# A change to a kernel

A Trainium2 kernel in Tile. Each change is traced through the code before it is run; then its result is given, and at the end why.

## The kernel

This version passes the check below.

~~~python
from contextlib import ExitStack
import concourse.bass as bass
import concourse.tile as tile
from concourse import mybir
from concourse.masks import make_identity
from concourse._compat import with_exitstack
F32 = mybir.dt.float32
AF = mybir.ActivationFunctionType
ALU = mybir.AluOpType
AX = mybir.AxisListType
P = 128
B = 32
NB = P // B
EPS = 1e-5
NEG_BIG = 1e10
SLOPE = 0.2
TINY = 1e-37
G = 2
STEP = 22.4
FILL = 11.0
LEAD = 5 * (STEP - FILL)
IO = 13
class Order:
    def __init__(self):
        self.todo = []
    def at(self, place, fn, *args):
        self.todo.append((place, len(self.todo), fn, args))
    def issue(self):
        for _, _, fn, args in sorted(self.todo, key=lambda t: t[:2]):
            fn(*args)
@with_exitstack
def gat_then_hypergraph_kernel(
    ctx: ExitStack,
    tc: tile.TileContext,
    x: bass.AP,
    adj: bass.AP,
    w0: bass.AP,
    b0: bass.AP,
    a_self: bass.AP,
    a_neigh: bass.AP,
    w1t: bass.AP,
    b1: bass.AP,
    gamma: bass.AP,
    beta: bass.AP,
    w2t: bass.AP,
    b2: bass.AP,
    out: bass.AP,
):
    nc = tc.nc
    N, C, F = x.shape
    H, _, U = w0.shape
    DH = w1t.shape[1]
    KF = F // P
    KH = DH // P
    HB = H // 2
    FB = HB * U
    QH = H // 4
    E = 2 * HB
    U1 = U + 1
    const = ctx.enter_context(tc.tile_pool(name="const", bufs=1))
    io = ctx.enter_context(tc.tile_pool(name="io", bufs=IO))
    wk = ctx.enter_context(tc.tile_pool(name="wk", bufs=2))
    dr = ctx.enter_context(tc.tile_pool(name="dr", bufs=2, space=bass.MemoryType.DRAM))
    gp = ctx.enter_context(tc.tile_pool(name="gp", bufs=2))
    sm = ctx.enter_context(tc.tile_pool(name="sm", bufs=4))
    ps = ctx.enter_context(tc.tile_pool(name="ps", bufs=4, space=bass.MemoryType.PSUM))
    pa = ctx.enter_context(tc.tile_pool(name="pa", bufs=1, space=bass.MemoryType.PSUM))
    ctx.enter_context(tc.manual_schedule())
    def psum(name):
        return ps.tile([P, 512], F32, tag="ps", name=name)
    def psum4(name):
        return pa.tile([P, 4, 512], F32, tag="pa", name=name)
    ident = const.tile([P, P], F32, name="ident")
    make_identity(nc, ident)
    neghalf = const.tile([P, 1], F32, name="neghalf")
    nc.gpsimd.memset(neghalf, -0.5)
    S = [dict() for _ in range(N)]
    SP = [dict() for _ in range(N // G)]
    def load_x(n):
        S[n]["xt"] = io.tile([P, F], F32, tag="xt", name=f"xt_{n}")
        nc.sync.dma_start(S[n]["xt"], x[n])
    def load_adj(g):
        s = SP[g]
        s["at"] = gp.tile([P, G, P], F32, tag="at", name=f"at_{g}")
        nc.sync.dma_start(s["at"], adj[g * G : (g + 1) * G].rearrange("n c e -> c n e"))
        s["w"] = gp.tile([P, G, P], F32, tag="w", name=f"w_{g}")
        nc.sync.dma_start(s["w"], adj[g * G : (g + 1) * G, 0, :].partition_broadcast(P))
    load_x(0)
    ROWS = (a_self, a_neigh, b0, b1, b2)
    rows = const.tile([1, 4 * F + DH], F32, name="rows")
    gb = const.tile([2 * KH, P], F32, name="gb")
    at_row = 0
    row_of = []
    for v in ROWS:
        flat = v.rearrange("h u -> (h u)") if len(v.shape) == 2 else v
        width = flat.shape[0]
        nc.scalar.dma_start(rows[:, at_row : at_row + width], flat.unsqueeze(0))
        row_of.append(at_row)
        at_row += width
    nc.scalar.dma_start(gb[0:KH], gamma.rearrange("(k p) -> k p", p=P))
    nc.scalar.dma_start(gb[KH : 2 * KH], beta.rearrange("(k p) -> k p", p=P))
    load_adj(0)
    w0_sb = const.tile([P, KF, 2, FB + E], F32, name="w0_sb")
    w1_sb = const.tile([P, KF, DH], F32, name="w1_sb")
    w2_sb = const.tile([P, KH, F], F32, name="w2_sb")
    def load_w0(k):
        for b in range(2):
            nc.sync.dma_start(
                w0_sb[:, k, b, 0:FB].rearrange("p (h u) -> p h u", h=HB),
                w0[b * HB : (b + 1) * HB, k * P : (k + 1) * P, :].rearrange(
                    "h p u -> p h u"
                ),
            )
    def load_w1():
        nc.sync.dma_start(w1_sb, w1t.rearrange("(k p) h -> p k h", p=P))
    def load_w2():
        nc.sync.dma_start(w2_sb, w2t.rearrange("(k p) o -> p k o", p=P))
    ones = const.tile([1, P], F32, name="ones")
    nc.vector.memset(ones, 1.0)
    b0_bc = const.tile([P, F], F32, name="b0_bc")
    b1_bc = const.tile([P, DH], F32, name="b1_bc")
    b2_bc = const.tile([P, F], F32, name="b2_bc")
    bw_bc = const.tile([P, F], F32, name="bw_bc")
    gbT = const.tile([P, 2 * KH], F32, name="gbT")
    gmean = const.tile([P, KH], F32, name="gmean")
    a_bc = [psum(f"a_bc_{t}") for t in range(2)]
    an_bc = wk.tile([P, F], F32, tag="h1", name="an_bc")
    def spread(out, at):
        nc.tensor.matmul(out, ones, rows[:, at : at + F], start=True, stop=True)
    def score_rows():
        for t in range(2):
            spread(a_bc[t], row_of[t])
        nc.scalar.copy(an_bc, a_bc[1])
    def score_weights(k):
        for t in range(2):
            prod = wk.tile([P, 2, FB], F32, tag=("v", "zT")[t], name=f"prod_{t}_{k}")
            (nc.vector, nc.gpsimd)[t].tensor_tensor(
                prod,
                w0_sb[:, k, :, 0:FB],
                (a_bc[0], an_bc)[t].rearrange("p (b c) -> p b c", b=2),
                ALU.mult,
            )
            nc.vector.tensor_reduce(
                w0_sb[:, k, :, FB + t * HB : FB + (t + 1) * HB],
                prod.rearrange("p b (h u) -> p b h u", u=U),
                AX.X,
                ALU.add,
            )
    def bias_rows(i, out):
        for q in range(out.shape[1] // F):
            t = psum(f"bias_{i}_{q}")
            spread(t, row_of[i] + q * F)
            nc.scalar.copy(out[:, q * F : (q + 1) * F], t)
    def turn_gb():
        t = psum("gb_ps")
        nc.tensor.transpose(t[:, 0 : 2 * KH], gb, ident[0 : 2 * KH, 0 : 2 * KH])
        nc.vector.tensor_copy(gbT, t[:, 0 : 2 * KH])
        nc.vector.tensor_scalar(gmean, gbT[:, 0:KH], 1.0 / DH, None, ALU.mult)
    EW = P + QH
    pads = []
    for i in range(2):
        pad = const.tile([P, 2 * EW], F32, name=f"pad_{i}")
        nc.vector.memset(pad, 0.0)
        nc.vector.memset(
            pad[:, 0:P].rearrange("p (q y) -> p q y", y=32)[:, :, QH : 2 * QH], 1.0
        )
        nc.vector.memset(
            pad[:, P : 2 * P].rearrange("p (q y) -> p q y", y=32)[:, :, 0:QH], 1.0
        )
        pads.append(pad)
    dh = const.tile([P, QH], F32, name="dh")
    iq = ident.rearrange("p (q y) -> p q y", y=32)
    for j in range(QH):
        nc.vector.tensor_reduce(
            dh[:, j : j + 1], iq[:, :, j : 2 * QH : QH], AX.XY, ALU.add
        )
    diag = const.tile([P, QH, P], F32, name="diag")
    nc.vector.tensor_copy(diag, dh.unsqueeze(2).to_broadcast([P, QH, P]))
    NF = 4
    feats = []
    for i in range(NF):
        t = const.tile([P, H, U1], F32, name=f"feats_{i}")
        nc.gpsimd.memset(t[:, :, U : U + 1], 1.0)
        feats.append(t)
    sw = {}
    def second_rows(key, ks):
        if 0 in ks:
            sw[key] = psum(f"{key}_ps")
        col = gbT[:, KH : 2 * KH] if key == "bw" else gmean
        for k in ks:
            nc.tensor.matmul(
                sw[key],
                col[:, k : k + 1].to_broadcast([P, P]),
                w2_sb[:, k],
                start=(k == 0),
                stop=(k == KH - 1),
            )
    def second_weights():
        nc.scalar.copy(bw_bc, sw["bw"])
        for k in range(KH):
            nc.vector.scalar_tensor_tensor(
                w2_sb[:, k], w2_sb[:, k], gbT[:, k : k + 1], sw["cm"], ALU.mult, ALU.subtract
            )
    def norm_stats(n, key, pieces):
        st = sm.tile([P, len(pieces), 6], F32, tag="st", name=f"st_{key}{n}")
        for j, piece in enumerate(pieces):
            nc.vector.bn_stats(st[:, j, :], piece)
        S[n]["st" + key] = st
    def norm_rstd(n, key):
        mv = sm.tile([P, 2], F32, tag="mv", name=f"mv_{key}{n}")
        nc.vector.bn_aggr(mv, S[n].pop("st" + key))
        ve = sm.tile([P, 1], F32, tag="ve", name=f"ve_{key}{n}")
        nc.gpsimd.tensor_scalar(ve, mv[:, 1:2], EPS, None, ALU.add)
        rstd = sm.tile([P, 1], F32, tag="rstd" + key, name=f"rstd_{key}{n}")
        nc.gpsimd.tensor_tensor(rstd, ve, neghalf, ALU.pow)
        S[n]["mv" + key], S[n]["rstd" + key] = mv, rstd
    def norm_relu(n, key, out, xt):
        mv, rstd = S[n].pop("mv" + key), S[n].pop("rstd" + key)
        nmr = sm.tile([P, 1], F32, tag="nmr" + key, name=f"nmr_{key}{n}")
        nc.gpsimd.tensor_scalar(nmr, mv[:, 0:1], -1.0, rstd, ALU.mult, ALU.mult)
        nc.scalar.activation(out, xt, AF.Relu, bias=nmr, scale=rstd)
    def send(n, key, rows, k):
        d = dr.tile([P, NB, k * B], F32, tag=key + "d", name=f"{key}d_{n}")
        S[n][key + "d"] = d
        nc.sync.dma_start(d, rows.rearrange("p b k y -> p b (k y)"))
    def fetch(n, key, k):
        d = S[n].pop(key + "d")
        m = wk.tile(
            [P, NB, k * B], F32, tag=key + "m", name=f"{key}m_{n}", bufs=1 + (key == "p")
        )
        S[n][key + "m"] = m
        for b in range(NB):
            nc.sync.dma_start(
                m[b * B : (b + 1) * B], d[:, b, :].rearrange("(a x) r -> x a r", x=B)
            )
    def turn(n, key, k, tag, bufs=2):
        S[n][tag] = wk.tile([P, k, P], F32, tag=tag, name=f"{tag}_{n}", bufs=bufs)
        nc.vector.transpose(
            S[n][tag].rearrange("p k (a x) -> p k a x", x=B),
            S[n].pop(key + "m").rearrange("p a (k y) -> p k a y", y=B),
        )
    def adj_masks(g):
        s = SP[g]
        s["neg"] = gp.tile([P, G, P], F32, tag="neg", name=f"neg_{g}")
        nc.gpsimd.tensor_scalar(s["neg"], s["at"], 1.0, NEG_BIG, ALU.subtract, ALU.mult)
        s["hm"] = gp.tile([P, G, P], F32, tag="hm", name=f"hm_{g}")
        nc.vector.tensor_scalar(s["hm"], s["at"], 0.0, None, ALU.not_equal)
        hw = s.pop("w")
        nc.vector.tensor_tensor(hw, s["hm"], hw, ALU.mult)
        deg = sm.tile([P, G], F32, tag="deg", name=f"deg_{g}")
        nc.vector.tensor_reduce(deg, hw, AX.X, ALU.add)
        pos = sm.tile([P, G], F32, tag="pos", name=f"pos_{g}")
        nc.vector.tensor_scalar(pos, deg, 0.0, None, ALU.is_gt)
        nc.vector.tensor_scalar(deg, deg, TINY, None, ALU.max)
        nc.vector.reciprocal(deg, deg)
        s["dn"] = gp.tile([P, G], F32, tag="dn", name=f"dn_{g}", bufs=8)
        nc.vector.tensor_tensor(s["dn"], deg, pos, ALU.mult)
    def adj_turn(g):
        s = SP[g]
        s["a_ps"] = psum(f"a_{g}")
        hm = s.pop("hm")
        for i in range(G):
            nc.tensor.transpose(s["a_ps"][:, i * P : (i + 1) * P], hm[:, i, :], ident)
    def adj_weigh(g):
        s = SP[g]
        a_v = s.pop("a_ps")[:, : G * P].rearrange("p (g c) -> p g c", g=G)
        s["hmT"] = gp.tile([P, G, P], F32, tag="hmT", name=f"hmT_{g}")
        nc.scalar.copy(s["hmT"], a_v)
        be = sm.tile([P, G], F32, tag="be", name=f"be_{g}")
        nc.vector.tensor_reduce(be, s["hmT"], AX.X, ALU.add)
        nc.vector.tensor_scalar(be, be, 1.0, None, ALU.max)
        nc.vector.reciprocal(be, be)
        s["hmb"] = gp.tile([P, G, P], F32, tag="hmb", name=f"hmb_{g}")
        for i in range(G):
            nc.vector.tensor_scalar(
                s["hmb"][:, i, :], s["hmT"][:, i, :], be[:, i : i + 1], None, ALU.mult
            )
    def adj_square(g):
        s = SP[g]
        s["k_ps"] = psum(f"k_{g}")
        hmT, hmb = s.pop("hmT"), s.pop("hmb")
        for i in range(G):
            nc.tensor.matmul(
                s["k_ps"][:, i * P : (i + 1) * P],
                hmT[:, i, :],
                hmb[:, i, :],
                start=True,
                stop=True,
            )
    def adj_keep(g):
        s = SP[g]
        s["kk"] = gp.tile([P, G, P], F32, tag="kk", name=f"kk_{g}", bufs=6)
        nc.scalar.copy(
            s["kk"].rearrange("p g c -> p (g c)"), s.pop("k_ps")[:, : G * P]
        )
    def relu_x(n):
        s = S[n]
        s["xn"] = wk.tile([P, NB, KF, B], F32, tag="xn", name=f"xn_{n}")
        norm_relu(
            n,
            "a",
            s["xn"].rearrange("p b k y -> p k b y"),
            s["xt"].rearrange("p (k b y) -> p k b y", k=KF, y=B),
        )
    def features(n):
        s = S[n]
        s["f"] = psum4(f"f_{n}")
        hT = s.pop("hT")
        for k in range(KF):
            for b in range(2):
                nc.tensor.matmul(
                    s["f"][:, b, 0 : FB + E],
                    hT[:, k, :],
                    w0_sb[:, k, b, :],
                    start=(k == 0),
                    stop=(k == KF - 1),
                )
    def keep_features(n):
        s = S[n]
        f = s.pop("f")
        pad = pads[n % 2]
        for t in range(2):
            nc.vector.tensor_copy(
                pad[:, t * EW : t * EW + P]
                .rearrange("p (b q y) -> p b q y", b=2, y=32)[:, :, :, 0:QH],
                f[:, 0:2, FB + t * HB : FB + (t + 1) * HB].rearrange(
                    "p b (q j) -> p b q j", j=QH
                ),
            )
        nc.vector.tensor_tensor(
            feats[n % NF].rearrange("p (b h) u -> p b h u", b=2)[:, :, :, 0:U],
            f[:, 0:2, 0:FB].rearrange("p b (h u) -> p b h u", u=U),
            b0_bc.rearrange("p (b h u) -> p b h u", b=2, u=U),
            ALU.add,
        )
    def turn_e(n):
        s = S[n]
        s["eT"] = psum(f"eT_{n}")
        pad = pads[n % 2]
        for t in range(2):
            nc.tensor.transpose(
                s["eT"][:, t * P : (t + 1) * P], pad[:, t * P : (t + 1) * P], ident
            )
    def keep_e(n):
        s = S[n]
        eT = s.pop("eT")
        s["lt"] = wk.tile([P, P], F32, tag="lt", bufs=1, name=f"lt_{n}")
        nc.scalar.copy(s["lt"], eT[:, 0:P])
        s["rt"] = wk.tile([P, QH, P], F32, tag="rt", bufs=1, name=f"rt_{n}")
        nc.vector.tensor_tensor(
            s["rt"], diag, eT[:, P : 2 * P].unsqueeze(1).to_broadcast([P, QH, P]), ALU.mult
        )
    def scores(n):
        s = S[n]
        s["d"] = psum4(f"d_{n}")
        lt, rt = s.pop("lt"), s.pop("rt")
        for q in range(4):
            rows = slice(32 * q, 32 * q + 2 * QH)
            nc.tensor.matmul(
                s["d"][:, q, 0 : QH * P],
                lt[rows, :],
                rt[rows].rearrange("k h j -> k (h j)"),
                start=True,
                stop=True,
            )
    def leaky(n):
        s = S[n]
        d = s.pop("d")[:, :, 0 : QH * P]
        s["sc"] = wk.tile([P, H, P], F32, tag="sc", name=f"sc_{n}")
        part = s["sc"].rearrange("p (q h) j -> p q (h j)", q=4)
        nc.scalar.mul(part, d, SLOPE)
        s["dp"] = d, part
    def leaky_max(n):
        d, part = S[n].pop("dp")
        nc.vector.tensor_tensor(part, d, part, ALU.max)
    def mask(n):
        s = S[n]
        neg = SP[n // G]["neg"][:, n % G : n % G + 1, :]
        nc.gpsimd.tensor_tensor(s["sc"], s["sc"], neg.to_broadcast([P, H, P]), ALU.add)
    def row_max(n):
        s = S[n]
        s["nmx"] = sm.tile([P, H], F32, tag="nmx", name=f"nmx_{n}")
        nc.vector.tensor_reduce(s["nmx"], s["sc"], AX.X, ALU.max, negate=True)
    def exps(n):
        s = S[n]
        nmx, sc = s.pop("nmx"), s.pop("sc")
        s["pp"] = wk.tile([P, NB, H, B], F32, tag="pp", name=f"pp_{n}")
        for h in range(H):
            nc.scalar.activation(
                s["pp"][:, :, h, :],
                sc[:, h, :].rearrange("p (b y) -> p b y", y=B),
                AF.Exp,
                bias=nmx[:, h : h + 1],
            )
    def attend(n):
        s = S[n]
        s["av"] = psum4(f"av_{n}")
        pT = s.pop("pT")
        for h in range(H):
            b, j = divmod(h, HB)
            nc.tensor.matmul(
                s["av"][:, b, j * U1 : (j + 1) * U1],
                pT[:, h, :],
                feats[n % NF][:, h, :],
                start=True,
                stop=True,
            )
    def add_attention(n):
        s = S[n]
        av = s.pop("av")[:, 0:2, 0 : HB * U1].rearrange("p b (h u) -> p b h u", u=U1)
        rsum = sm.tile([P, 2, HB], F32, tag="rsum", name=f"rsum_{n}")
        nc.vector.reciprocal(rsum, av[:, :, :, U])
        o = wk.tile([P, 2, HB, U], F32, tag="o", name=f"o_{n}", bufs=1)
        for b in range(2):
            nc.vector.scalar_tensor_tensor(
                o[:, b],
                av[:, b, :, 0:U],
                0.0,
                rsum[:, b, :].unsqueeze(2).to_broadcast([P, HB, U]),
                ALU.max,
                ALU.mult,
            )
        nc.gpsimd.tensor_tensor(
            s["xt"], s["xt"], o.rearrange("p b h u -> p (b h u)"), ALU.add
        )
    def relu_h(n):
        s = S[n]
        s["h1"] = wk.tile([P, F], F32, tag="h1", name=f"h1_{n}")
        norm_relu(n, "b", s["h1"], s["xt"])
    def first_conv(n):
        s = S[n]
        s["z"] = psum(f"z_{n}")
        for k in range(KF):
            nc.tensor.matmul(
                s["z"][:, k * P : (k + 1) * P],
                s["h1"][:, k * P : (k + 1) * P],
                SP[n // G]["kk"][:, n % G, :],
                start=True,
                stop=True,
            )
    def keep_z(n):
        s = S[n]
        s["zT"] = wk.tile([P, KF, P], F32, tag="zT", name=f"zT_{n}")
        nc.scalar.copy(s["zT"].rearrange("p k c -> p (k c)"), s.pop("z"))
    def residual(n):
        s = S[n]
        nc.gpsimd.tensor_tensor(s["xt"], s["xt"], s["h1"], ALU.add)
        nc.gpsimd.tensor_tensor(s["xt"], s["xt"], b2_bc, ALU.add)
    def hidden(n, q, part):
        s = S[n]
        if part == 0:
            s[f"u{q}"] = psum(f"u_{n}_{q}")
        for k in range(part * KF // 2, (part + 1) * KF // 2):
            nc.tensor.matmul(
                s[f"u{q}"],
                s["zT"][:, k, :],
                w1_sb[:, k, q * 512 : (q + 1) * 512],
                start=(k == 0),
                stop=(k == KF - 1),
            )
    def keep_hidden(n, q):
        s = S[n]
        cols = slice(q * 512, (q + 1) * 512)
        if q == 0:
            s["r"] = wk.tile([P, NB, KH, B], F32, tag="r", name=f"r_{n}")
        a = wk.tile([P, 512], F32, tag="a", name=f"a_{n}_{q}")
        nc.vector.scalar_tensor_tensor(
            a,
            s.pop(f"u{q}"),
            SP[n // G]["dn"][:, n % G : n % G + 1],
            b1_bc[:, cols],
            ALU.mult,
            ALU.add,
        )
        nc.scalar.activation(
            s["r"][:, :, q * 4 : (q + 1) * 4, :].rearrange("p b k y -> p k b y"),
            a.rearrange("p (k b y) -> p k b y", k=4, y=B),
            AF.Relu,
        )
    def outward(n, ks):
        s = S[n]
        if 0 in ks:
            s["vp"] = psum(f"v_{n}")
        for k in ks:
            nc.tensor.matmul(
                s["vp"],
                s["rT"][:, k, :],
                w2_sb[:, k, :],
                start=(k == 0),
                stop=(k == KH - 1),
            )
    def keep_v(n):
        s = S[n]
        s["v"] = wk.tile([P, F], F32, tag="v", name=f"v_{n}")
        s.pop("mvc")
        nc.vector.scalar_tensor_tensor(
            s["v"], s.pop("vp"), s.pop("rstdc"), bw_bc, ALU.mult, ALU.add
        )
    def second_conv(n):
        s = S[n]
        s["y"] = psum(f"y_{n}")
        nc.tensor.matmul(
            s["y"], SP[n // G]["kk"][:, n % G, :], s.pop("v"), start=True, stop=True
        )
    def finish(n):
        s = S[n]
        nc.vector.scalar_tensor_tensor(
            s["xt"],
            s.pop("y"),
            SP[n // G]["dn"][:, n % G : n % G + 1],
            s["xt"],
            ALU.mult,
            ALU.add,
        )
        nc.sync.dma_start(out[n], s.pop("xt"))
    order = Order()
    order.at(-30, score_rows)
    for k in range(KF):
        order.at(-40 + k, load_w0, k)
        order.at(-12 + k, score_weights, k)
    order.at(-12, bias_rows, 2, b0_bc)
    order.at(-11.5, turn_gb)
    order.at(-6, load_w1)
    order.at(9.5, bias_rows, 3, b1_bc)
    order.at(9.6, bias_rows, 4, b2_bc)
    order.at(9.7, load_w2)
    order.at(30.1, second_rows, "bw", range(4))
    order.at(34.1, second_rows, "bw", range(4, KH))
    order.at(38.1, second_rows, "cm", range(4))
    order.at(42.1, second_rows, "cm", range(4, KH))
    order.at(46, second_weights)
    for n in range(N):
        t = max(n * FILL, n * STEP - LEAD)
        if n % G == 0:
            g = n // G
            if g:
                order.at(t - 41, load_adj, g)
            order.at(t - 19.2, adj_masks, g)
            order.at(t - 10.8, adj_turn, g)
            order.at(t - 10.4, adj_weigh, g)
            order.at(t + 11.6, adj_square, g)
            order.at(t + 12.1, adj_keep, g)
        if n > 0:
            order.at(t - 34, load_x, n)
        order.at(t - 22, lambda n: norm_stats(n, "a", [S[n]["xt"]]), n)
        order.at(t - 21.5, norm_rstd, n, "a")
        order.at(t - 15.3, relu_x, n)
        order.at(t - 14.3, lambda n: send(n, "x", S[n].pop("xn"), KF), n)
        order.at(t - 11.3, lambda n: fetch(n, "x", KF), n)
        order.at(t - 4.6, lambda n: turn(n, "x", KF, "hT"), n)
        order.at(t, features, n)
        order.at(t + 3.6, keep_features, n)
        order.at(t + 6.2, turn_e, n)
        order.at(t + 6.5, keep_e, n)
        order.at(t + 8.2, scores, n)
        order.at(t + 8.9, leaky, n)
        order.at(t + 10.0, leaky_max, n)
        order.at(t + 11.3, mask, n)
        order.at(t + 13.7, row_max, n)
        order.at(t + 15.0, exps, n)
        order.at(t + 17.7, lambda n: send(n, "p", S[n].pop("pp"), H), n)
        order.at(t + 20.6, lambda n: fetch(n, "p", H), n)
        t += STEP
        order.at(t + 8.4, lambda n: turn(n, "p", H, "pT"), n)
        order.at(t + 15, attend, n)
        order.at(t + 16.7, add_attention, n)
        order.at(t + 19.4, lambda n: norm_stats(n, "b", [S[n]["xt"]]), n)
        order.at(t + 20.2, norm_rstd, n, "b")
        order.at(t + 21.3, relu_h, n)
        t += STEP
        order.at(t - 0.2, residual, n)
        order.at(t + 3.6, first_conv, n)
        order.at(t + 4.5, keep_z, n)
        order.at(t + 6.4, hidden, n, 0, 0)
        order.at(t + 8.8, hidden, n, 0, 1)
        order.at(t + 10.5, keep_hidden, n, 0)
        order.at(t + 12.0, hidden, n, 1, 0)
        order.at(t + 13.5, hidden, n, 1, 1)
        order.at(t + 15.2, keep_hidden, n, 1)
        order.at(t + 18.4, lambda n: send(n, "r", S[n]["r"], KH), n)
        order.at(
            t + 17.1,
            lambda n: norm_stats(
                n,
                "c",
                [
                    S[n]["r"][:, q * 2 : (q + 1) * 2].rearrange("p b k y -> p (b k y)")
                    for q in range(2)
                ],
            ),
            n,
        )
        order.at(t + 18, norm_rstd, n, "c")
        order.at(t + 21.5, lambda n: fetch(n, "r", KH), n)
        t += STEP
        order.at(t + 14.6, lambda n: turn(n, "r", KH, "rT", 3), n)
        order.at(t + 17, outward, n, range(6))
        t += STEP
        order.at(t + 4.4, outward, n, range(6, KH))
        order.at(t + 7.2, keep_v, n)
        order.at(t + 11.0, second_conv, n)
        order.at(t + 12.0, finish, n)
    order.issue()
def kernel(**inputs):
    import numpy as np
    import concourse.bacc as bacc
    from concourse.bass_utils import run_bass_kernel_spmd
    nc = bacc.Bacc("TRN2", target_bir_lowering=False, num_devices=1)
    given = [
        ("x", inputs["x"]),
        ("adj", inputs["adj"]),
        ("w0", inputs["L0_gnn_W"]),
        ("b0", inputs["L0_gnn_b"]),
        ("a_self", inputs["L0_gnn_a_self"]),
        ("a_neigh", inputs["L0_gnn_a_neigh"]),
        ("w1t", np.asarray(inputs["L1_gnn_W1"]).T),
        ("b1", inputs["L1_gnn_b1"]),
        ("gamma", inputs["L1_gnn_gamma"]),
        ("beta", inputs["L1_gnn_beta"]),
        ("w2t", np.asarray(inputs["L1_gnn_W2"]).T),
        ("b2", inputs["L1_gnn_b2"]),
    ]
    arrays, args = {}, []
    for name, a in given:
        a = np.ascontiguousarray(a)
        arrays[f"in_{name}"] = a
        args.append(
            nc.dram_tensor(
                f"in_{name}", a.shape, mybir.dt.from_np(a.dtype), kind="ExternalInput"
            ).ap()
        )
    out = nc.dram_tensor("out_0", arrays["in_x"].shape, F32, kind="ExternalOutput").ap()
    with tile.TileContext(nc) as tc:
        gat_then_hypergraph_kernel(tc, *args, out)
    r = run_bass_kernel_spmd(nc, [arrays], core_ids=[0])
    return r.results[0]["out_0"]
~~~

## The check

Each version is built for the chip and then run in the instruction-level simulator with its race detector on. The run must end, and the outputs must be finite and agree with the reference within bounds. A version can fail by a data race, a semaphore race, a deadlock, NaN or inf, wrong values, a read of memory that it has not written, or a refusal by the build. The simulator fills memory that was never written with NaN and refuses most reads of bytes that still belong to an earlier tile. Tile gives a tile its slot at its first write; tiles of one tag take their slots in the order in which the code first writes them, while other ready work may be reordered; a deadlock over slots is found when the kernel is built.

## Change 1, to the kernel above

~~~diff
--- before.py
+++ after.py
@@ -20,6 +20,7 @@
 FILL = 11.0
 LEAD = 5 * (STEP - FILL)
 IO = 13
+DIRECT = 4
 class Order:
     def __init__(self):
         self.todo = []
@@ -183,11 +184,10 @@
         nc.gpsimd.memset(t[:, :, U : U + 1], 1.0)
         feats.append(t)
     sw = {}
-    def second_rows(key, ks):
-        if 0 in ks:
-            sw[key] = psum(f"{key}_ps")
+    def second_rows(key):
+        sw[key] = psum(f"{key}_ps")
         col = gbT[:, KH : 2 * KH] if key == "bw" else gmean
-        for k in ks:
+        for k in range(KH):
             nc.tensor.matmul(
                 sw[key],
                 col[:, k : k + 1].to_broadcast([P, P]),
@@ -195,8 +195,9 @@
                 start=(k == 0),
                 stop=(k == KH - 1),
             )
+        if key == "bw":
+            nc.scalar.copy(bw_bc, sw["bw"])
     def second_weights():
-        nc.scalar.copy(bw_bc, sw["bw"])
         for k in range(KH):
             nc.vector.scalar_tensor_tensor(
                 w2_sb[:, k], w2_sb[:, k], gbT[:, k : k + 1], sw["cm"], ALU.mult, ALU.subtract
@@ -219,11 +220,20 @@
         nmr = sm.tile([P, 1], F32, tag="nmr" + key, name=f"nmr_{key}{n}")
         nc.gpsimd.tensor_scalar(nmr, mv[:, 0:1], -1.0, rstd, ALU.mult, ALU.mult)
         nc.scalar.activation(out, xt, AF.Relu, bias=nmr, scale=rstd)
+    def blocks(n, rows):
+        if n < DIRECT:
+            return rows.rearrange("p (k b y) -> p k b y", b=NB, y=B)
+        return rows.rearrange("p (b k y) -> p k b y", b=NB, y=B)
     def send(n, key, rows, k):
+        S[n][key + "r"] = rows
+        if n < DIRECT:
+            return
         d = dr.tile([P, NB, k * B], F32, tag=key + "d", name=f"{key}d_{n}")
         S[n][key + "d"] = d
-        nc.sync.dma_start(d, rows.rearrange("p b k y -> p b (k y)"))
+        nc.sync.dma_start(d, rows.rearrange("p (b c) -> p b c", b=NB))
     def fetch(n, key, k):
+        if n < DIRECT:
+            return
         d = S[n].pop(key + "d")
         m = wk.tile(
             [P, NB, k * B], F32, tag=key + "m", name=f"{key}m_{n}", bufs=1 + (key == "p")
@@ -234,7 +244,20 @@
                 m[b * B : (b + 1) * B], d[:, b, :].rearrange("(a x) r -> x a r", x=B)
             )
     def turn(n, key, k, tag, bufs=2):
+        rows = S[n].pop(key + "r")
         S[n][tag] = wk.tile([P, k, P], F32, tag=tag, name=f"{tag}_{n}", bufs=bufs)
+        if n < DIRECT:
+            for q in range(k // 4):
+                t = psum(f"{key}t_{n}_{q}")
+                for j in range(4):
+                    at = (q * 4 + j) * P
+                    nc.tensor.transpose(t[:, j * P : (j + 1) * P], rows[:, at : at + P], ident)
+                half = S[n][tag][:, q * 4 : (q + 1) * 4, :].rearrange("p k c -> p (k c)")
+                if q:
+                    nc.scalar.copy(half, t)
+                else:
+                    nc.vector.tensor_copy(half, t)
+            return
         nc.vector.transpose(
             S[n][tag].rearrange("p k (a x) -> p k a x", x=B),
             S[n].pop(key + "m").rearrange("p a (k y) -> p k a y", y=B),
@@ -295,11 +318,11 @@
         )
     def relu_x(n):
         s = S[n]
-        s["xn"] = wk.tile([P, NB, KF, B], F32, tag="xn", name=f"xn_{n}")
+        s["xn"] = wk.tile([P, F], F32, tag="xn", name=f"xn_{n}")
         norm_relu(
             n,
             "a",
-            s["xn"].rearrange("p b k y -> p k b y"),
+            blocks(n, s["xn"]),
             s["xt"].rearrange("p (k b y) -> p k b y", k=KF, y=B),
         )
     def features(n):
@@ -384,10 +407,10 @@
     def exps(n):
         s = S[n]
         nmx, sc = s.pop("nmx"), s.pop("sc")
-        s["pp"] = wk.tile([P, NB, H, B], F32, tag="pp", name=f"pp_{n}")
+        s["pp"] = wk.tile([P, H * P], F32, tag="pp", name=f"pp_{n}")
         for h in range(H):
             nc.scalar.activation(
-                s["pp"][:, :, h, :],
+                blocks(n, s["pp"])[:, h],
                 sc[:, h, :].rearrange("p (b y) -> p b y", y=B),
                 AF.Exp,
                 bias=nmx[:, h : h + 1],
@@ -462,7 +485,7 @@
         s = S[n]
         cols = slice(q * 512, (q + 1) * 512)
         if q == 0:
-            s["r"] = wk.tile([P, NB, KH, B], F32, tag="r", name=f"r_{n}")
+            s["r"] = wk.tile([P, DH], F32, tag="r", name=f"r_{n}")
         a = wk.tile([P, 512], F32, tag="a", name=f"a_{n}_{q}")
         nc.vector.scalar_tensor_tensor(
             a,
@@ -473,7 +496,7 @@
             ALU.add,
         )
         nc.scalar.activation(
-            s["r"][:, :, q * 4 : (q + 1) * 4, :].rearrange("p b k y -> p k b y"),
+            blocks(n, s["r"])[:, q * 4 : (q + 1) * 4],
             a.rearrange("p (k b y) -> p k b y", k=4, y=B),
             AF.Relu,
         )
@@ -520,15 +543,13 @@
         order.at(-12 + k, score_weights, k)
     order.at(-12, bias_rows, 2, b0_bc)
     order.at(-11.5, turn_gb)
-    order.at(-6, load_w1)
+    order.at(2, load_w1)
     order.at(9.5, bias_rows, 3, b1_bc)
     order.at(9.6, bias_rows, 4, b2_bc)
-    order.at(9.7, load_w2)
-    order.at(30.1, second_rows, "bw", range(4))
-    order.at(34.1, second_rows, "bw", range(4, KH))
-    order.at(38.1, second_rows, "cm", range(4))
-    order.at(42.1, second_rows, "cm", range(4, KH))
-    order.at(46, second_weights)
+    order.at(24, load_w2)
+    order.at(50.1, second_rows, "bw")
+    order.at(58.1, second_rows, "cm")
+    order.at(59, second_weights)
     for n in range(N):
         t = max(n * FILL, n * STEP - LEAD)
         if n % G == 0:
@@ -583,10 +604,7 @@
             lambda n: norm_stats(
                 n,
                 "c",
-                [
-                    S[n]["r"][:, q * 2 : (q + 1) * 2].rearrange("p b k y -> p (b k y)")
-                    for q in range(2)
-                ],
+                [S[n]["r"][:, q * 512 : (q + 1) * 512] for q in range(2)],
             ),
             n,
         )
~~~

### Trace

1. The diff, hunk by hunk.
- `DIRECT = 4`: a new constant that splits trips n = 0..3 from the rest.
- `second_rows(key)`: all KH matmuls in one call, one `ps` bank. The `bw` copy to `bw_bc` moves here from `second_weights`.
- `blocks`, `send`, `fetch`, `turn`: for n < 4 there is no DRAM trip. `turn` does PE transposes into k//4 new `ps` tiles, copied out by DVE (q = 0) and ACT (q = 1).
- `xn`, `pp`, `r` become flat tiles under the same tags (`wk`, 2 slots). Writers go through `blocks`.
- `load_w1` moves to 2, `load_w2` to 24, the row sums to 50.1 and 58.1, `second_weights` to 59.
- `norm_stats` "c" takes contiguous halves of `r`.

2. Shapes. F = 512 gives KF = 4, and the two 512-wide halves give DH = 1024, KH = 8. H is a multiple of 4. For n < 4, `"p (k b y) -> p k b y"` is plain column order, so `rows[:, at : at + P]` is chunk k, and its transpose puts feature on partitions and node on columns. The old path gave m[(b x), a, (k y)], whose 32x32 turn yields the same layout. For n >= 4, `"p (b k y)"` matches the old tile byte for byte. Each half of `r` is 512 values, and their joint mean and variance do not depend on order. Values agree.

3. Names. `send` sets "xr", "pr", "rr"; `turn` pops them. None collides with "r", "rd" or "rstdc". The ACT and DVE may read PSUM, and the transposes are fp32 into one 2 KiB bank. Legal.

4. Is anything moved past its reader? `load_w1` at 2 precedes the first `hidden` at 44.8 + 6.4 = 51.2. `load_w2` at 24 precedes 50.1. Both sums read raw `w2_sb` before 59. The first `outward` is at 67.2 + 17 = 84.2, and `bw_bc` is read at 96.8. Closed.

5. Trip times from `t = max(n * FILL, n * STEP - LEAD)`, LEAD = 57: t0..t5 = 0, 11, 22, 33, 44, 55; t6 = 77.4; t7 = 99.8.

6. Do `xn` and `pp` still fit two slots? Their last reader for n < 4 is now the PE in `turn`. `xn` lives t-15.3 to t-4.6, 10.7 against a spacing of 11. `pp` lives t+15 to t+30.8, 15.8, so at most two are live. Closed by `bufs=2`.

7. Does `r` fit? First write is `keep_hidden(n, 0)` at t+55.3. Before, the last reader was the send at t+63.2. Now it is `turn(n, "r", ...)` at t+67.2+14.6 = t+81.8, a life of 26.5. r_0 is 55.3 to 81.8, r_1 66.3 to 92.8, r_2 77.3 on, r_3 88.3 on. Three are wanted at once with two slots. So ACT, at `keep_hidden(2, 0)`, must stop until the PE transposes r_0, and at `keep_hidden(3, 0)` until it transposes r_1. Such an overlap alone is no cycle, since `rm` in the old code (one slot, 66.3 to 81.8, next fetch 77.3) also waited across engines. The question is whether PE can reach those transposes with ACT stopped.

8. First stop, r_2 at 77.3. PE goes on with `features(6)` 77.4, `hidden(2, 1)` 78.8 and 80.3, `attend(4)` and `first_conv(3)` 81.4, `turn` 81.8. `first_conv(3)` needs `relu_h(3)`, ACT at 76.7, already past. `attend(4)` needs the `pa` slot of f_6, freed by DVE `keep_features` at 81.0. `ps` tiles open: u_2_1 and z_3, then the two transposed halves: exactly 4 slots, since u_2_0 is freed by DVE at 77.3. PE gets through and r_0 is released.

9. Second stop, r_3 at 88.3: ACT waits for r_1's transposes on PE at 92.8. Open `ps` tiles in PE order:
- v_0, opened by `outward(0, range(6))` at 84.2, freed by `keep_v(0)` at 96.8, after PE work at 94.0;
- k_3, opened by `adj_square(3)` at t6+11.6 = 89.0, freed by `adj_keep(3)`, an `nc.scalar.copy` at 89.5, behind the stopped ACT instruction;
- u_3_1, opened at 89.8, freed by DVE at 93.0;
- z_4, opened by `first_conv(4)` at 44+48.4 = 92.4, freed by `keep_z(4)`, ACT at 93.3, behind the stop.
That is all four `ps` slots. `first_conv(4)` itself is not held: `relu_h(4)` is ACT at 87.7, and `attend(5)` finds `pa` free after `leaky_max(6)` on DVE at 87.4.

10. Then `turn(1, "r", ...)` at 92.8 asks `psum` for a fifth tile. Can any of the four be freed first? v_0 needs later PE matmuls. k_3 and z_4 need ACT, which waits for r_1, which waits for this very transpose. u_3_1 needs the DVE read at 93.0, which stands behind DVE's own `tensor_copy(half, t)` from 92.8, which waits for the transpose. Every exit closes into a cycle: ACT on the r slot, PE on the ps slot, DVE on PE.

11. Could the engines overtake? The Trainium skill's PSUM page says ScalarE and VectorE queues are strict FIFO, and matmuls start and complete in program order. Only the builder could place `adj_keep(3)` ahead of the activation. `tc.manual_schedule()` and the hand-set places of `Order` point to the written order being kept, though its exact rule is not printed. N is not printed either: k_3 exists when n = 6 does, and IO = 13 with t reaching past five trips suggests more than eight.

12. Other `turn` places, briefly. `x` at -4.6, 6.4, 17.4, 28.4 and `p` at 30.8 to 63.8 meet at most a hidden or score tile beside their own; `bw` at 50.1 is freed at once and `cm` by 59. Their `ps` sums stay within 4.

13. Weighing. Values, layouts and operand rules hold, and no access goes unordered, since Tile places the waits. The fault is the longer life of `r` in two slots together with extra `ps` tiles: around place 92.8, r_3's write, k_3's copy and r_1's transposes wait on each other. The forecast is a deadlock over slots found at the build, less sure only because the builder may move the copy of k_3 forward.

Verdict before the run: it deadlocks (chance of passing: 25 in 100).

### Result

The version deadlocked.

~~~text
DeadlockException: Deadlock detected!
Tile r_3_1122 (needed by I-1125, InstActivation from kernel.py::498) is waiting for a slot of tag 'r' of pool 'wk' (bufs=2); all of that tag's slots are held by r_1_894, r_2_991.
Tile rt_1_0_1170 (needed by I-1171, InstMatmult from kernel.py::254) is waiting for a slot of tag 'ps' of pool 'ps' (bufs=4); all of that tag's slots are held by k_3_1134, u_3_1_1139, v_0_1074, z_4_1155.
If the tiles on a line above must be live at the same time, raise bufs= for their tag or give some of them another tag.
  line 651, in kernel: with tile.TileContext(nc) as tc:
~~~

## Trying a fix

Steps 7, 9 and 10 found it: I-1125 writes r_3 while r_1, r_2 hold 'r'; rt_1_0 (I-1171) wants the 'ps' slots of k_3, u_3_1, v_0, z_4. Direct trips must release r sooner; turning them after send costs no extra space.

~~~diff
--- before.py
+++ after.py
@@ -612,5 +612,9 @@
         order.at(t + 21.5, lambda n: fetch(n, "r", KH), n)
         t += STEP
-        order.at(t + 14.6, lambda n: turn(n, "r", KH, "rT", 3), n)
+        order.at(
+            t + (-3.6 if n < DIRECT else 14.6),
+            lambda n: turn(n, "r", KH, "rT", 3),
+            n,
+        )
         order.at(t + 17, outward, n, range(6))
         t += STEP
~~~

Direct turns of r land at 63.6, 74.6, 85.6 and 96.6, after each send, so r_0 and r_1 are released before r_2 and r_3 are written. The risk moves to rT, but rT_3 at 96.6 follows the last use of rT_0 at 94.0. The fullest PSUM point, 96.6, holds v_0, v_1, u_4_0 and one rt tile: four slots. The old wait of rm_5 on rm_4 remains, as in the passing kernel. A pass is likely. Chance of passing: 88 in 100.

The patched version passed the check.

The run confirms that earlier direct turns clear the deadlock over slots; the patched version was not run on a chip. It cures the fault and keeps all of change 1's direct path. It gives up slack: PE turns `r` 3.6 places after `keep_hidden(n, 1)`, and `rT` is held longer. "The fullest PSUM point" has an equal at 106.2 if n reaches 7: `v_1`, `v_2`, `u_5_0`, `eT_7`.

## Why change 1 failed

A tile keeps its slot until its last access, here its last reader; the code's places and the message bear this out. A wait for a slot is harmless while the engines that free it can still run, and fatal when they wait behind it. Before change 1 the send at t+63.2 ended `r`'s life 7.9 after its first write, and `turn` took no `ps` tile, so the early spacing of 11.0 was safe.

On a chip. The build stops while the instructions are being ordered, so no program exists and nothing reaches a chip.

The trace in hindsight. Steps 7, 9 and 10 decided it and hold. Step 8 also agrees with the run: the first stop passes and `r_0` gets released.

The condition under which `k_3` exists, left open in step 11, is settled by the message, and its doubt whether the builder would move `adj_keep(3)` ahead is settled by the stop. Step 12's "stay within 4" was stated without a count; the pass of the patched version, which leaves those places alone, is consistent with it. No second fault appeared.

To carry over. When a change moves a tile's last reader later, as the on-chip transpose did here, recompute the tile's life against `bufs` and the trip spacing. If a slot must then be waited for, ask whether the engines that free it can still run. Where the new reader needs a slot itself, list the tiles of that tag open at its place and which engine frees each. With the round trip gone, the transpose may also be placed earlier.
